# A change to a kernel

A Trainium2 kernel in raw Bass. Each change is traced through the code before it is run; then its result is given, and at the end why.

## The inputs

From the reference program:

~~~python
kernel_name = 'mk_xattn_seq_d2_seqx_r2_06daf4'
~~~

The reference program's inputs, by name, type and shape:

~~~text
x: float32 [8, 512, 1024]
ctx_2048: float32 [8, 512, 1024]
L0_xattn_Wq: float32 [64, 512]
L0_xattn_bq: float32 [64]
L0_xattn_Wk: float32 [64, 512]
L0_xattn_bk: float32 [64]
L0_xattn_Wv: float32 [512, 512]
L0_xattn_bv: float32 [512]
L1_xattn_theta_w: float32 [256, 512]
L1_xattn_theta_b: float32 [256]
L1_xattn_phi_w: float32 [256, 512]
L1_xattn_phi_b: float32 [256]
L1_xattn_g_w: float32 [256, 512]
L1_xattn_g_b: float32 [256]
L1_xattn_w_w: float32 [512, 256]
L1_xattn_w_b: float32 [512]
L1_xattn_bn_gamma: float32 [512]
L1_xattn_bn_beta: float32 [512]
L1_xattn_bn_mean: float32 [512]
L1_xattn_bn_var: float32 [512]
~~~

## The kernel

This version passes the check below.

~~~python
import concourse.bass as bass
from concourse import mybir
from contextlib import ExitStack
F = mybir.dt.float32
R = mybir.dt.float32r
ALU = mybir.AluOpType
ACT = mybir.ActivationFunctionType
AX = mybir.AxisListType
NB = 8
C = 512
N = 1024
CI = 256
EPS = 1e-5
HI, LO = 0, 1
PASSES = ((HI, HI), (HI, LO), (LO, HI))
PER = dict(
    k=2, q=2, S=8, T=8, M=8, B=2, g=36,
    t1k=1, t1q=1, khi=1, qhi=1, vhi=8, exp=8, pghi=8, Thi=8, mt1=1, mthi=1, Bhi=2,
    xhi=8, thhi=4, x2hi=4, x1hi=4,
    kf=1, qf=1, klo=2, qlo=1, gf=36, mx=8, rec=8, norm=8, Tlo=8, mtf=1, mtlo=1, Blo=2, x2lo=4, oa=8,
    pglo=8, xlo=8, x1lo=4,
)
G_V, G_PG, G_PV, G_TH, G_WY = 0, 8, 16, 24, 28
W_K, W_Q, W_V, W_PG, W_TH, W_O = range(6)
MM_COUNT = dict(k=8, q=8, v=12, S=4, pg=12, T=8, M=4, B=12, PV=12, th=12, wy=6)
def batch_steps():
    s = [("k", 0), ("k", 1), ("q", 0), ("q", 1), ("v", 0), ("k2",), ("v", 1), ("v", 2), ("q2",)]
    s += [("v", m) for m in range(3, 8)]
    s += [("S", 0), ("pg", 0), ("pg", 1), ("S", 1), ("T", 0), ("M", 0), ("pg", 2), ("S", 2), ("T", 1), ("M", 1),
          ("pg", 3), ("S", 3), ("T", 2), ("M", 2), ("pg", 4), ("S", 4), ("T", 3), ("M", 3), ("pg", 5), ("M", 4),
          ("pg", 6), ("M", 5), ("pg", 7), ("S", 5), ("T", 4), ("M", 6)]
    s += [("PV", 0, 0, 0), ("S", 6), ("T", 5), ("M", 7), ("PV", 0, 0, 1), ("S", 7), ("T", 6), ("PV", 0, 1, 0), ("B",),
          ("PV", 0, 1, 1), ("T", 7), ("PV", 0, 2, 0), ("PV", 0, 2, 1), ("PV", 0, 3, 0), ("PV", 0, 3, 1)]
    s += [("PV", 1, c, p) for c in range(4) for p in range(2)]
    s += [("x2", 0), ("th", 0, 0), ("x2", 1), ("th", 0, 1), ("x2", 2), ("th", 1, 0), ("x2", 3), ("th", 1, 1)]
    s += [("x1", 0), ("wy", 0, 0), ("x1", 1), ("wy", 0, 1), ("x1", 2), ("wy", 0, 2), ("x1", 3), ("wy", 0, 3)]
    s += [("wy", 1, o) for o in range(4)]
    return s
def start_steps():
    return [("w", W_K), ("x2", 0), ("x2", 1), ("x2", 2), ("x2", 3), ("w", W_Q), ("x1", 0),
            ("x1", 1), ("x1", 2), ("x1", 3), ("w", W_V)]
LATE = {("v", 2): [("w", W_PG)], ("v", 4): [("w", W_TH)], ("v", 5): [("w", W_O)], ("v", 6): [("consts",)]}
def all_steps():
    out = [(0, s) for s in start_steps()]
    for b in range(NB):
        for s in batch_steps():
            if b == 0 and s in LATE:
                out += [(0, w) for w in LATE[s]]
            if s[0] in ("x2", "x1"):
                if b + 1 < NB:
                    out.append((b + 1, s))
            else:
                out.append((b, s))
    return out
def xattn_kernel(nc, x, ctx2, wkT, wqT, wvT, wpgT, thT, woT, brow, cols, out):
    with ExitStack() as stack:
        def sem(name):
            return stack.enter_context(nc.semaphore(name))
        base = 16512
        def at(name, shape, dt, offset):
            return nc.alloc_sbuf_tensor_at(name, shape, dt, offset=offset)
        o = base
        wk = at("wk", [128, 4, 128], R, o); o += 2048
        wq = at("wq", [128, 4, 128], R, o); o += 2048
        wv = at("wv", [128, 2, 4, 512], R, o); o += 16384
        wpg = at("wpg", [128, 2, 4, 512], R, o); o += 16384
        wth = at("wth", [128, 2, 4, 256], R, o); o += 8192
        wo = at("wo", [128, 2, 2, 512], R, o); o += 8192
        br = at("br", [128, 512], F, o); o += 2048
        ident = at("ident", [128, 128], F, o); o += 512
        cl = at("cl", [128, 32], F, o); o += 128
        acol = at("acol", [128, 16], F, o); o += 64
        ecol = at("ecol", [128, 16], F, o); o += 64
        nmax = at("nmax", [128, 8], F, o); o += 32
        rsum = at("rsum", [128, 8], F, o); o += 32
        rec = at("rec", [128, 8], F, o); o += 32
        ra = o; o += 32768
        x1s = at("x1s", [128, 2, 4, 1024], R, ra)
        vT = at("vT", [128, 2, 8, 512], R, ra)
        rb = o; o += 32768
        x2s = at("x2s", [128, 2, 4, 1024], R, rb)
        pt1 = at("pt1", [128, 2, 8, 512], R, rb)
        rc = o; o += 32768
        pt0 = at("pt0", [128, 2, 8, 512], R, rc)
        xms1 = at("xms1", [128, 4, 2, 512], R, rc)
        th = at("th", [128, 2, 2, 1024], R, rc + 16384)
        wv_f = at("wv_f", [128, 4, 512], F, rc)
        wpg_f = at("wpg_f", [128, 4, 512], F, rc + 8192)
        wth_f = at("wth_f", [128, 4, 256], F, rc + 16384)
        wo_f = at("wo_f", [128, 2, 512], F, rc + 20480)
        wk_f = at("wk_f", [128, 4, 64], F, rc + 24576)
        wq_f = at("wq_f", [128, 4, 64], F, rc + 25600)
        rd = o; o += 16384
        xms0 = at("xms0", [128, 4, 2, 512], R, rd)
        pgs = [at(f"pgs{i}", [128, 2, 512], R, rd + 4096 * i) for i in range(2)]
        pgf = [at(f"pgf{i}", [128, 512], F, rd + 8192 + 2048 * i) for i in range(2)]
        mtf = at("mtf", [128, 2, 256], F, rd + 8192)
        mts = at("mts", [128, 2, 2, 256], R, rd + 12288)
        k1 = at("k1", [128, 1024], F, rd)
        kf = at("kf", [128, 1024], F, rd + 4096)
        q1 = at("q1", [128, 1024], F, rd + 8192)
        qf = at("qf", [128, 1024], F, rd + 12288)
        re = o; o += 20480
        st = [at(f"st{i}", [128, 1024], F, re + 4096 * i) for i in range(5)]
        P = [at(f"P{i}", [128, 1024], F, re + 4096 * i) for i in range(2)]
        qs = at("qs", [128, 1024], R, re + 8192)
        khi = at("khi", [128, 1024], R, re + 12288)
        klo = at("klo", [128, 1024], R, re + 16384)
        xr = [at(f"xr{i}", [128, 512], F, o + 2048 * i) for i in range(4)]; o += 8192
        bm = at("bm", [128, 2, 2, 512], R, o); o += 8192
        pS = stack.enter_context(nc.psum_tensor("pS", [128, 2, 512], F))
        pT = stack.enter_context(nc.psum_tensor("pT", [128, 2, 512], F))
        pG = [stack.enter_context(nc.psum_tensor(f"pG{i}", [128, 512], F)) for i in range(2)]
        pM = stack.enter_context(nc.psum_tensor("pM", [128, 2, 512], F))
        sems = {n: sem("s_" + n) for n in PER}
        s_wd = [sem(f"s_wd{i}") for i in range(6)]
        s_cd, s_bd = sem("s_cd"), sem("s_bd")
        s_whi, s_wlo = sem("s_whi"), sem("s_wlo")
        s_id, s_pw, s_cst = sem("s_id"), sem("s_pw"), sem("s_cst")
        s_x2d = [sem(f"s_x2d{c}") for c in range(4)]
        s_x1d = [sem(f"s_x1d{c}") for c in range(4)]
        s_xr = [sem(f"s_xr{i}") for i in range(4)]
        s_st = [sem(f"s_st{i}") for i in range(4)]
        def wait(eng, name, b, i=0):
            n = PER[name] * b + i + 1
            if n > 0:
                eng.wait_ge(sems[name], n)
        def done(ins, name):
            ins.then_inc(sems[name], 1)
        def st2(c):
            return st[c]
        def st1(c):
            return st[4] if c == 0 else st[c - 1]
        def xms(h):
            return xms1 if h else xms0
        def pt(h):
            return pt1 if h else pt0
        bv = lambda c: cl[:, c:c + 1]
        thb = lambda k: cl[:, 4 + k:5 + k]
        gain = lambda c: acol[:, c:c + 1]
        cst = lambda c: acol[:, 8 + c:9 + c]
        W_RAW = [wk_f, wq_f, wv_f, wpg_f, wth_f, wo_f]
        def w_split(i, part):
            if i == W_K:
                return wk[:, :, 64 * part:64 * part + 64]
            if i == W_Q:
                return wq[:, :, 64 * part:64 * part + 64]
            return [wv, wpg, wth, wo][i - 2][:, part, :, :]
        def bank_of(i):
            if i >= G_WY and i % 4 < 2:
                return pT[:, i % 4, :]
            return pG[i % 2][:, :]
        block = stack.enter_context(nc.Block())
        @block.sync
        def _(eng):
            def load_x2(b, c):
                eng.dma_start(st2(c)[:, :], ctx2[b, 128 * c:128 * c + 128, :]).then_inc(s_x2d[c], 16)
            def load_x1(b, c):
                if c >= 1:
                    wait(eng, "x2lo", b, c - 1)
                eng.dma_start(st1(c)[:, :], x[b, 128 * c:128 * c + 128, :]).then_inc(s_x1d[c], 16)
            def load_xr(b, u):
                if u < 4:
                    if b:
                        eng.wait_ge(s_st[u], 32 * b)
                else:
                    wait(eng, "xlo", b, u - 4)
                h, c = divmod(u, 4)
                eng.dma_start(xr[c][:, :], x[b, 128 * c:128 * c + 128, 512 * h:512 * h + 512]).then_inc(s_xr[c], 16)
            def load_w(i, src):
                eng.dma_start(W_RAW[i][:, :, :], src.rearrange("(c p) n -> p c n", p=128)).then_inc(s_wd[i], 16)
            load_w(W_K, wkT)
            for c in range(4):
                load_x2(0, c)
            eng.dma_start(cl[:, 0:28], cols).then_inc(s_cd, 16)
            load_w(W_Q, wqT)
            for c in range(4):
                load_x1(0, c)
            load_w(W_V, wvT)
            load_w(W_PG, wpgT)
            eng.dma_start(br[:, :], brow.partition_broadcast(128)).then_inc(s_bd, 16)
            load_w(W_TH, thT)
            load_w(W_O, woT)
            for b in range(NB):
                for u in range(7):
                    load_xr(b, u)
                if b + 1 < NB:
                    wait(eng, "T", b, 7)
                    for c in range(4):
                        load_x2(b + 1, c)
                    load_x1(b + 1, 0)
                load_xr(b, 7)
                if b + 1 < NB:
                    for c in range(1, 4):
                        load_x1(b + 1, c)
                for h in range(2):
                    for c in range(4):
                        wait(eng, "oa", b, 4 * h + c)
                        eng.dma_start(out[b, 128 * c:128 * c + 128, 512 * h:512 * h + 512], xr[c][:, :])\
                           .then_inc(s_st[c], 16)
            for c in range(4):
                eng.wait_ge(s_st[c], 32 * NB)
        @block.tensor
        def _(eng):
            mm = eng.matmul
            def g_bank(b, i):
                if i >= G_WY + 2:
                    wait(eng, "gf", b, i - 4)
                elif i >= G_WY:
                    wait(eng, "Tlo", b, 7)
                elif i >= 2:
                    wait(eng, "gf", b, i - 2)
                elif b:
                    wait(eng, "gf", b - 1, G_WY + 6 + i)
                return bank_of(i)
            def do_k(b, h):
                eng.wait_ge(s_wlo, W_K + 1)
                if h == 0 and b:
                    wait(eng, "exp", b - 1, 7)
                for c in range(4):
                    wait(eng, "x2lo", b, c)
                    for part in (HI, LO):
                        last = mm(pS[:, h, :], wk[:, c, :], x2s[:, part, c, 512 * h:512 * h + 512],
                                  start=(c == 0 and part == HI), stop=(c == 3 and part == LO))
                done(last, "k")
            def do_q(b, h):
                eng.wait_ge(s_wlo, W_Q + 1)
                if h == 0 and b:
                    wait(eng, "gf", b - 1, G_WY + 5)
                for c in range(4):
                    wait(eng, "x1lo", b, c)
                    for part in (HI, LO):
                        last = mm(pT[:, h, :], wq[:, c, :], x1s[:, part, c, 512 * h:512 * h + 512],
                                  start=(c == 0 and part == HI), stop=(c == 3 and part == LO))
                done(last, "q")
            def from_x2(b, m, i, w):
                bank = g_bank(b, i)
                for c in range(4):
                    for n, (l, r) in enumerate(PASSES):
                        last = mm(bank, x2s[:, l, c, 128 * m:128 * m + 128], w[:, r, c, :],
                                  start=(c == 0 and n == 0), stop=(c == 3 and n == 2))
                done(last, "g")
            def do_v(b, m):
                eng.wait_ge(s_wlo, W_V + 1)
                from_x2(b, m, G_V + m, wv)
            def do_pg(b, j):
                eng.wait_ge(s_wlo, W_PG + 1)
                from_x2(b, j, G_PG + j, wpg)
            def do_S(b, t):
                if t == 0:
                    wait(eng, "klo", b, 1)
                    wait(eng, "qlo", b)
                else:
                    wait(eng, "exp", b, t - 1)
                for h in range(2):
                    mm(pS[:, h, :], qs[:, 128 * t:128 * t + 128], khi[:, 512 * h:512 * h + 512],
                       start=True, stop=False)
                    last = mm(pS[:, h, :], qs[:, 128 * t:128 * t + 128], klo[:, 512 * h:512 * h + 512],
                              start=False, stop=True)
                done(last, "S")
            def do_T(b, t):
                eng.wait_ge(s_id, 2)
                wait(eng, "norm", b, t)
                if t:
                    wait(eng, "Tlo", b, t - 1)
                for m in range(8):
                    last = eng.transpose(pT[:, m // 4, 128 * (m % 4):128 * (m % 4) + 128],
                                         P[t % 2][:, 128 * m:128 * m + 128], ident[:, :])
                done(last, "T")
            def do_M(b, j):
                wait(eng, "pglo", b, j)
                if j == 0 and b:
                    wait(eng, "Blo", b - 1, 1)
                for ct in range(2):
                    g = pgs[j % 2][:, :, 256 + 128 * ct:256 + 128 * ct + 128]
                    mm(pM[:, ct, :], g[:, HI, :], pgs[j % 2][:, :, 0:256], start=(j == 0), stop=False)
                    last = mm(pM[:, ct, 0:256], g[:, LO, :], pgs[j % 2][:, HI, 0:256], start=False, stop=(j == 7))
                done(last, "M")
            def do_B(b):
                eng.wait_ge(s_wlo, W_O + 1)
                wait(eng, "mtlo", b)
                for k in range(2):
                    for ct in range(2):
                        for n, (l, r) in enumerate(PASSES):
                            last = mm(pM[:, k, :], mts[:, l, ct, 128 * k:128 * k + 128], wo[:, r, ct, :],
                                      start=(ct == 0 and n == 0), stop=(ct == 1 and n == 2))
                    done(last, "B")
            def do_PV(b, h, c, part):
                i = G_PV + 4 * h + c
                if part == 0:
                    bank = g_bank(b, i)
                    wait(eng, "Tlo", b, 4 * h + 3)
                bank = bank_of(i)
                for m in range(4 * part, 4 * part + 4):
                    for n, (l, r) in enumerate(PASSES):
                        last = mm(bank, vT[:, l, m, 128 * c:128 * c + 128], pt(h)[:, r, m, :],
                                  start=(m == 0 and n == 0), stop=(m == 7 and n == 2))
                if part == 1:
                    done(last, "g")
            def do_th(b, h, k):
                eng.wait_ge(s_wlo, W_TH + 1)
                bank = g_bank(b, G_TH + 2 * h + k)
                for c in range(4):
                    wait(eng, "xlo", b, 4 * h + c)
                    for n, (l, r) in enumerate(PASSES):
                        last = mm(bank, wth[:, l, c, 128 * k:128 * k + 128], xms(h)[:, c, r, :],
                                  start=(c == 0 and n == 0), stop=(c == 3 and n == 2))
                done(last, "g")
            def do_wy(b, h, c):
                bank = g_bank(b, G_WY + 4 * h + c)
                wait(eng, "gf", b, G_TH + 2 * h + 1)
                wait(eng, "Blo", b, 1)
                for k in range(2):
                    for n, (l, r) in enumerate(PASSES):
                        last = mm(bank, bm[:, l, k, 128 * c:128 * c + 128], th[:, r, k, 512 * h:512 * h + 512],
                                  start=(k == 0 and n == 0), stop=(k == 1 and n == 2))
                done(last, "g")
            do = dict(k=do_k, q=do_q, v=do_v, S=do_S, pg=do_pg, T=do_T, M=do_M, B=do_B, PV=do_PV, th=do_th, wy=do_wy)
            for b, s in all_steps():
                if s[0] in do:
                    do[s[0]](b, *s[1:])
        @block.scalar
        def _(eng):
            act = eng.activation
            def do_w(b, i):
                eng.wait_ge(s_wd[i], 16)
                act(w_split(i, HI), W_RAW[i][:, :, :], ACT.Copy).then_inc(s_whi, 1)
            def do_x2(b, c):
                eng.wait_ge(s_x2d[c], 16 * (b + 1))
                if b:
                    wait(eng, "g", b - 1, G_PV + 7)
                done(act(x2s[:, HI, c, :], st2(c)[:, :], ACT.Copy), "x2hi")
            def do_x1(b, c):
                eng.wait_ge(s_x1d[c], 16 * (b + 1))
                if b:
                    wait(eng, "g", b - 1, G_PV + 7)
                done(act(x1s[:, HI, c, :], st1(c)[:, :], ACT.Copy), "x1hi")
            def do_k(b, h):
                if h == 0:
                    return
                wait(eng, "k", b, 1)
                if b:
                    wait(eng, "oa", b - 1, 3)
                done(act(k1[0:64, :], pS[64:128, :, :], ACT.Copy), "t1k")
            def do_q(b, h):
                if h == 0:
                    return
                wait(eng, "q", b, 1)
                done(act(q1[0:64, :], pT[64:128, :, :], ACT.Copy), "t1q")
            def do_k2(b):
                wait(eng, "kf", b)
                wait(eng, "x2lo", b, 3)
                act(khi[0:64, :], kf[0:64, :], ACT.Copy)
                done(act(khi[64:128, :], kf[0:64, :], ACT.Copy), "khi")
            def do_q2(b):
                wait(eng, "qf", b)
                done(act(qs[0:64, :], qf[0:64, :], ACT.Copy), "qhi")
            def do_v(b, m):
                wait(eng, "g", b, G_V + m)
                done(act(vT[:, HI, m, :], bank_of(G_V + m), ACT.Copy), "vhi")
            def do_S(b, t):
                wait(eng, "mx", b, t)
                if t >= 2:
                    wait(eng, "T", b, t - 2)
                done(act(P[t % 2][:, :], pS[:, :, :], ACT.Exp, bias=nmax[:, t:t + 1],
                         accum_out=rsum[:, t:t + 1]), "exp")
            def do_pg(b, j):
                wait(eng, "gf", b, G_PG + j)
                if j >= 2:
                    wait(eng, "M", b, j - 2)
                done(act(pgs[j % 2][:, HI, :], pgf[j % 2][:, :], ACT.Copy), "pghi")
            def do_T(b, t):
                wait(eng, "T", b, t)
                if t == 0 and b:
                    wait(eng, "oa", b - 1, 7)
                n = 128 * (t % 4)
                done(act(pt(t // 4)[:, HI, :, n:n + 128], pT[:, :, :].rearrange("p h (m n) -> p (h m) n", n=128),
                         ACT.Copy), "Thi")
            def do_M(b, j):
                if j < 7:
                    return
                wait(eng, "M", b, 7)
                wait(eng, "pglo", b, 7)
                done(act(mtf[:, :, :], pM[:, :, 256:512], ACT.Copy, scale=1.0 / N), "mt1")
                wait(eng, "mtf", b)
                done(act(mts[:, HI, :, :], mtf[:, :, :], ACT.Copy), "mthi")
            def do_B(b):
                for k in range(2):
                    wait(eng, "B", b, k)
                    done(act(bm[:, HI, k, :], pM[:, k, :], ACT.Copy), "Bhi")
            def do_PV(b, h, c, part):
                if part == 0:
                    return
                wait(eng, "gf", b, G_PV + 4 * h + c)
                done(act(xms(h)[:, c, HI, :], xr[c][:, :], ACT.Copy), "xhi")
            def do_th(b, h, k):
                i = G_TH + 2 * h + k
                wait(eng, "g", b, i)
                if b == 0 and h == 0 and k == 0:
                    eng.wait_ge(s_cd, 16)
                done(act(th[:, HI, k, 512 * h:512 * h + 512], bank_of(i), ACT.Identity, bias=thb(k)), "thhi")
            do = dict(w=do_w, x2=do_x2, x1=do_x1, k=do_k, q=do_q, k2=do_k2, q2=do_q2, v=do_v, S=do_S, pg=do_pg, T=do_T, M=do_M, B=do_B,
                      PV=do_PV, th=do_th)
            for b, s in all_steps():
                if s[0] in do:
                    do[s[0]](b, *s[1:])
        @block.vector
        def _(eng):
            tt = eng.tensor_tensor
            stt = eng.scalar_tensor_tensor
            def do_w(b, i):
                eng.wait_ge(s_whi, i + 1)
                tt(w_split(i, LO), W_RAW[i][:, :, :], w_split(i, HI).bitcast(F), ALU.subtract).then_inc(s_wlo, 1)
            def do_consts(b):
                eng.wait_ge(s_cd, 16)
                eng.wait_ge(s_pw, 2)
                tt(acol[:, 4:8], cl[:, 22:26], cl[:, 14:18], ALU.subtract).then_inc(s_cst, 1)
                tt(acol[:, 0:4], acol[:, 0:4], cl[:, 6:10], ALU.mult).then_inc(s_cst, 1)
                eng.wait_ge(s_cst, 2)
                tt(acol[:, 4:8], acol[:, 4:8], acol[:, 0:4], ALU.mult).then_inc(s_cst, 1)
                eng.wait_ge(s_cst, 3)
                tt(acol[:, 8:12], acol[:, 4:8], cl[:, 10:14], ALU.add).then_inc(s_cst, 1)
                eng.wait_ge(s_cst, 4)
            def do_x2(b, c):
                wait(eng, "x2hi", b, c)
                done(tt(x2s[:, LO, c, :], st2(c)[:, :], x2s[:, HI, c, :].bitcast(F), ALU.subtract), "x2lo")
            def do_x1(b, c):
                if b == 0:
                    wait(eng, "x1hi", b, c)
                    done(tt(x1s[:, LO, c, :], st1(c)[:, :], x1s[:, HI, c, :].bitcast(F), ALU.subtract), "x1lo")
            def do_k(b, h):
                if h == 0:
                    return
                if b == 0:
                    eng.wait_ge(s_cd, 16)
                wait(eng, "t1k", b)
                done(stt(out=kf[0:64, :], in0=pS[0:64, :, :], scalar=cl[0:64, 27:28], in1=k1[0:64, :],
                         op0=ALU.add, op1=ALU.add), "kf")
            def do_q(b, h):
                if h == 0:
                    return
                wait(eng, "t1q", b)
                done(stt(out=qf[0:64, :], in0=pT[0:64, :, :], scalar=cl[0:64, 26:27], in1=q1[0:64, :],
                         op0=ALU.add, op1=ALU.add), "qf")
            def do_k2(b):
                wait(eng, "khi", b)
                wait(eng, "x1lo", b, 0)
                done(tt(klo[0:64, :], kf[0:64, :], khi[0:64, :].bitcast(F), ALU.subtract), "klo")
                wait(eng, "klo", b, 0)
                done(eng.tensor_copy(klo[64:128, :], klo[0:64, :].bitcast(F)), "klo")
            def do_q2(b):
                wait(eng, "qhi", b)
                done(tt(qs[64:128, :], qf[0:64, :], qs[0:64, :].bitcast(F), ALU.subtract), "qlo")
            def do_v(b, m):
                wait(eng, "vhi", b, m)
                done(tt(vT[:, LO, m, :], bank_of(G_V + m), vT[:, HI, m, :].bitcast(F), ALU.subtract), "gf")
            def do_S(b, t):
                wait(eng, "S", b, t)
                done(eng.tensor_reduce(nmax[:, t:t + 1], pS[:, :, :], AX.XY, ALU.max, negate=True), "mx")
                wait(eng, "exp", b, t)
                done(eng.reciprocal(rec[:, t:t + 1], rsum[:, t:t + 1]), "rec")
                wait(eng, "rec", b, t)
                done(eng.tensor_scalar(P[t % 2][:, :], P[t % 2][:, :], rec[:, t:t + 1], None, ALU.mult), "norm")
            def do_pg(b, j):
                wait(eng, "g", b, G_PG + j)
                if b == 0 and j == 0:
                    eng.wait_ge(s_bd, 16)
                if j >= 2:
                    wait(eng, "pglo", b, j - 2)
                done(tt(pgf[j % 2][:, :], bank_of(G_PG + j), br[:, :], ALU.add), "gf")
            def do_T(b, t):
                wait(eng, "Thi", b, t)
                n = 128 * (t % 4)
                done(tt(pt(t // 4)[:, LO, :, n:n + 128], pT[:, :, :].rearrange("p h (m n) -> p (h m) n", n=128),
                        pt(t // 4)[:, HI, :, n:n + 128].bitcast(F), ALU.subtract), "Tlo")
            def do_M(b, j):
                if j < 7:
                    return
                wait(eng, "mt1", b)
                done(stt(out=mtf[:, :, :], in0=pM[:, :, 0:256], scalar=1.0 / N, in1=mtf[:, :, :],
                         op0=ALU.mult, op1=ALU.add), "mtf")
                wait(eng, "mthi", b)
                done(tt(mts[:, LO, :, :], mtf[:, :, :], mts[:, HI, :, :].bitcast(F), ALU.subtract), "mtlo")
            def do_B(b):
                for k in range(2):
                    wait(eng, "Bhi", b, k)
                    done(tt(bm[:, LO, k, :], pM[:, k, :], bm[:, HI, k, :].bitcast(F), ALU.subtract), "Blo")
            def do_PV(b, h, c, part):
                if part == 0:
                    return
                i = G_PV + 4 * h + c
                wait(eng, "g", b, i)
                eng.wait_ge(s_xr[c], 16 * (2 * b + h + 1))
                done(stt(out=xr[c][:, :], in0=bank_of(i), scalar=bv(c), in1=xr[c][:, :],
                         op0=ALU.add, op1=ALU.add), "gf")
            def do_th(b, h, k):
                i = G_TH + 2 * h + k
                wait(eng, "thhi", b, 2 * h + k)
                done(stt(out=th[:, LO, k, 512 * h:512 * h + 512], in0=bank_of(i), scalar=thb(k),
                         in1=th[:, HI, k, 512 * h:512 * h + 512].bitcast(F), op0=ALU.add, op1=ALU.subtract), "gf")
            def do_wy(b, h, c):
                i = G_WY + 4 * h + c
                wait(eng, "g", b, i)
                if h == 0:
                    wait(eng, "xlo", b, 4 + c)
                else:
                    eng.wait_ge(s_st[c], 16 * (2 * b + 1))
                done(stt(out=xr[c][:, :], in0=bank_of(i), scalar=gain(c), in1=xms(h)[:, c, LO, :].bitcast(F),
                         op0=ALU.mult, op1=ALU.add), "gf")
                wait(eng, "gf", b, i)
                done(stt(out=xr[c][:, :], in0=xr[c][:, :], scalar=cst(c), in1=xms(h)[:, c, HI, :].bitcast(F),
                         op0=ALU.add, op1=ALU.add), "oa")
            do = dict(w=do_w, consts=do_consts, x2=do_x2, x1=do_x1, k=do_k, q=do_q, k2=do_k2, q2=do_q2, v=do_v, S=do_S, pg=do_pg, T=do_T, M=do_M,
                      B=do_B, PV=do_PV, th=do_th, wy=do_wy)
            for b, s in all_steps():
                if s[0] in do:
                    do[s[0]](b, *s[1:])
        @block.gpsimd
        def _(eng):
            tt = eng.tensor_tensor
            def do_x1(b, c):
                if b == 0:
                    return
                wait(eng, "x1hi", b, c)
                done(tt(x1s[:, LO, c, :], st1(c)[:, :], x1s[:, HI, c, :].bitcast(F), ALU.subtract), "x1lo")
            def do_pg(b, j):
                wait(eng, "pghi", b, j)
                done(tt(pgs[j % 2][:, LO, :], pgf[j % 2][:, :], pgs[j % 2][:, HI, :].bitcast(F), ALU.subtract),
                     "pglo")
            def do_PV(b, h, c, part):
                if part == 0:
                    return
                wait(eng, "xhi", b, 4 * h + c)
                done(tt(xms(h)[:, c, LO, :], xr[c][:, :], xms(h)[:, c, HI, :].bitcast(F), ALU.subtract), "xlo")
            do = dict(x1=do_x1, pg=do_pg, PV=do_PV)
            eng.memset(ident[:, :], 0.0).then_inc(s_id, 1)
            eng.wait_ge(s_id, 1)
            eng.affine_select(out=ident[:, :], in_=ident[:, :], compare_op=ALU.not_equal, fill=1.0, base=0,
                              pattern=[[-1, 128]], channel_multiplier=1).then_inc(s_id, 1)
            eng.memset(ecol[:, 4:8], -0.5).then_inc(s_id, 1)
            eng.wait_ge(s_cd, 16)
            eng.tensor_scalar(ecol[:, 0:4], cl[:, 18:22], EPS, None, ALU.add).then_inc(s_pw, 1)
            eng.wait_ge(s_pw, 1)
            eng.wait_ge(s_id, 3)
            tt(acol[:, 0:4], ecol[:, 0:4], ecol[:, 4:8], ALU.pow).then_inc(s_pw, 1)
            for b, s in all_steps():
                if s[0] in do:
                    do[s[0]](b, *s[1:])
def kernel(**inputs):
    import numpy as _np
    import concourse.bacc as _bacc
    from concourse import mybir as _mybir
    from concourse.bass_utils import run_bass_kernel_spmd as _run
    a = {k: _np.asarray(v) for k, v in inputs.items()}
    def columns(v, n):
        return v.reshape(n, 128).T
    laid = {
        "x": a["x"],
        "ctx2": a["ctx_2048"],
        "wkT": a["L0_xattn_Wk"].T,
        "wqT": a["L0_xattn_Wq"].T,
        "wvT": a["L0_xattn_Wv"].T,
        "wpgT": _np.concatenate([a["L1_xattn_phi_w"].T, a["L1_xattn_g_w"].T], axis=1),
        "thT": a["L1_xattn_theta_w"].T,
        "woT": a["L1_xattn_w_w"].T,
        "brow": _np.concatenate([a["L1_xattn_phi_b"], a["L1_xattn_g_b"]]),
        "cols": _np.concatenate(
            [columns(a["L0_xattn_bv"], 4), columns(a["L1_xattn_theta_b"], 2), columns(a["L1_xattn_bn_gamma"], 4),
             columns(a["L1_xattn_bn_beta"], 4), columns(a["L1_xattn_bn_mean"], 4), columns(a["L1_xattn_bn_var"], 4),
             columns(a["L1_xattn_w_b"], 4)]
            + [_np.concatenate([a[n], a[n]]).reshape(128, 1) for n in ("L0_xattn_bq", "L0_xattn_bk")], axis=1),
    }
    nc = _bacc.Bacc("TRN2", target_bir_lowering=False, num_devices=1)
    arrays, args = {}, []
    for name, v in laid.items():
        v = _np.ascontiguousarray(v)
        arrays[f"in_{name}_dram"] = v
        args.append(nc.dram_tensor(f"in_{name}_dram", v.shape, _mybir.dt.from_np(v.dtype), kind="ExternalInput").ap())
    args.append(nc.dram_tensor("out_0_dram", (8, 512, 1024), _mybir.dt.float32, kind="ExternalOutput").ap())
    xattn_kernel(nc, *args)
    r = _run(nc, [arrays], core_ids=[0])
    return r.results[0]["out_0_dram"]
~~~

## The check

Each version is built for the chip and then run in the instruction-level simulator with its race detector on. The run must end, and the outputs must be finite and agree with the reference within bounds. A version can fail by a data race, a semaphore race, a deadlock, NaN or inf, wrong values, a read of memory that it has not written, or a refusal by the build. The simulator fills memory that was never written with NaN and refuses most reads of bytes that still belong to an earlier tile. The race detector takes semaphore waits and drains, with what follows from them, as order. Queue order serves between TensorE's matmuls and transposes, except in the row-tile case below; on another engine it does not order a compute instruction's write after an earlier compute instruction's read, whatever the distance. It also counts as data races, when nothing orders them, two engines on one PSUM bank and 32-partition quadrant, reads included; two matmuls from different row tiles of one tiling mode into one bank and quadrant; and two Pool instructions in which different Q7 cores both read or both write the same 16 partitions, the cores being counted from each operand's start partition. A wait on an engine's compute instruction covers its earlier compute instructions. Most reads of SBUF or PSUM bytes last written under another tensor's name are refused, padding included.

## Change 1, to the kernel above

~~~diff
--- before.py
+++ after.py
@@ -21,36 +21,38 @@
     pglo=8, xlo=8, x1lo=4,
 )
 G_V, G_PG, G_PV, G_TH, G_WY = 0, 8, 16, 24, 28
-W_K, W_Q, W_V, W_PG, W_TH, W_O = range(6)
+W_K, W_V, W_Q, W_PG, W_TH, W_O = 0, 1, 5, 6, 7, 8
 MM_COUNT = dict(k=8, q=8, v=12, S=4, pg=12, T=8, M=4, B=12, PV=12, th=12, wy=6)
-def batch_steps():
-    s = [("k", 0), ("k", 1), ("q", 0), ("q", 1), ("v", 0), ("k2",), ("v", 1), ("v", 2), ("q2",)]
-    s += [("v", m) for m in range(3, 8)]
+def batch_steps(b):
+    if b == 0:
+        s = [("k", 0), ("k", 1), ("w", W_Q), ("v", 0), ("k2",), ("x1", 0), ("v", 1), ("x1", 1), ("x1", 2), ("v", 2),
+             ("x1", 3), ("v", 3), ("q", 0), ("q", 1), ("w", W_PG), ("v", 4), ("q2",), ("v", 5), ("w", W_TH), ("v", 6),
+             ("w", W_O), ("v", 7), ("consts",)]
+    else:
+        s = [("k", 0), ("k", 1), ("q", 0), ("q", 1), ("v", 0), ("k2",), ("v", 1), ("v", 2), ("q2",)]
+        s += [("v", m) for m in range(3, 8)]
     s += [("S", 0), ("pg", 0), ("pg", 1), ("S", 1), ("T", 0), ("M", 0), ("pg", 2), ("S", 2), ("T", 1), ("M", 1),
           ("pg", 3), ("S", 3), ("T", 2), ("M", 2), ("pg", 4), ("S", 4), ("T", 3), ("M", 3), ("pg", 5), ("M", 4),
           ("pg", 6), ("M", 5), ("pg", 7), ("S", 5), ("T", 4), ("M", 6)]
     s += [("PV", 0, 0, 0), ("S", 6), ("T", 5), ("M", 7), ("PV", 0, 0, 1), ("S", 7), ("T", 6), ("PV", 0, 1, 0), ("B",),
           ("PV", 0, 1, 1), ("T", 7), ("PV", 0, 2, 0), ("PV", 0, 2, 1), ("PV", 0, 3, 0), ("PV", 0, 3, 1)]
     s += [("PV", 1, c, p) for c in range(4) for p in range(2)]
-    s += [("x2", 0), ("th", 0, 0), ("x2", 1), ("th", 0, 1), ("x2", 2), ("th", 1, 0), ("x2", 3), ("th", 1, 1)]
-    s += [("x1", 0), ("wy", 0, 0), ("x1", 1), ("wy", 0, 1), ("x1", 2), ("wy", 0, 2), ("x1", 3), ("wy", 0, 3)]
+    s += [("next x2", 0), ("th", 0, 0), ("next x2", 1), ("th", 0, 1), ("next x2", 2), ("th", 1, 0), ("next x2", 3),
+          ("th", 1, 1)]
+    s += [("next x1", 0), ("wy", 0, 0), ("next x1", 1), ("wy", 0, 1), ("next x1", 2), ("wy", 0, 2), ("next x1", 3),
+          ("wy", 0, 3)]
     s += [("wy", 1, o) for o in range(4)]
     return s
 def start_steps():
-    return [("w", W_K), ("x2", 0), ("x2", 1), ("x2", 2), ("x2", 3), ("w", W_Q), ("x1", 0),
-            ("x1", 1), ("x1", 2), ("x1", 3), ("w", W_V)]
-LATE = {("v", 2): [("w", W_PG)], ("v", 4): [("w", W_TH)], ("v", 5): [("w", W_O)], ("v", 6): [("consts",)]}
+    return [("w", W_K)] + [("x2", c) for c in range(4)] + [("w", W_V + c) for c in range(4)]
 def all_steps():
     out = [(0, s) for s in start_steps()]
     for b in range(NB):
-        for s in batch_steps():
-            if b == 0 and s in LATE:
-                out += [(0, w) for w in LATE[s]]
-            if s[0] in ("x2", "x1"):
-                if b + 1 < NB:
-                    out.append((b + 1, s))
-            else:
+        for s in batch_steps(b):
+            if not s[0].startswith("next"):
                 out.append((b, s))
+            elif b + 1 < NB:
+                out.append((b + 1, (s[0][5:], s[1])))
     return out
 def xattn_kernel(nc, x, ctx2, wkT, wqT, wvT, wpgT, thT, woT, brow, cols, out):
     with ExitStack() as stack:
@@ -75,7 +77,7 @@
         rsum = at("rsum", [128, 8], F, o); o += 32
         rec = at("rec", [128, 8], F, o); o += 32
         ra = o; o += 32768
-        x1s = at("x1s", [128, 2, 4, 1024], R, ra)
+        x1s_next = at("x1s", [128, 2, 4, 1024], R, ra)
         vT = at("vT", [128, 2, 8, 512], R, ra)
         rb = o; o += 32768
         x2s = at("x2s", [128, 2, 4, 1024], R, rb)
@@ -84,12 +86,10 @@
         pt0 = at("pt0", [128, 2, 8, 512], R, rc)
         xms1 = at("xms1", [128, 4, 2, 512], R, rc)
         th = at("th", [128, 2, 2, 1024], R, rc + 16384)
-        wv_f = at("wv_f", [128, 4, 512], F, rc)
-        wpg_f = at("wpg_f", [128, 4, 512], F, rc + 8192)
-        wth_f = at("wth_f", [128, 4, 256], F, rc + 16384)
-        wo_f = at("wo_f", [128, 2, 512], F, rc + 20480)
-        wk_f = at("wk_f", [128, 4, 64], F, rc + 24576)
-        wq_f = at("wq_f", [128, 4, 64], F, rc + 25600)
+        x1s_first = at("x1s_first", [128, 2, 4, 1024], R, rc)
+        wv_f = at("wv_f", [128, 4, 512], F, ra)
+        wk_f = at("wk_f", [128, 4, 64], F, ra + 8192)
+        wq_f = at("wq_f", [128, 4, 64], F, ra + 30720)
         rd = o; o += 16384
         xms0 = at("xms0", [128, 4, 2, 512], R, rd)
         pgs = [at(f"pgs{i}", [128, 2, 512], R, rd + 4096 * i) for i in range(2)]
@@ -106,14 +106,17 @@
         qs = at("qs", [128, 1024], R, re + 8192)
         khi = at("khi", [128, 1024], R, re + 12288)
         klo = at("klo", [128, 1024], R, re + 16384)
-        xr = [at(f"xr{i}", [128, 512], F, o + 2048 * i) for i in range(4)]; o += 8192
-        bm = at("bm", [128, 2, 2, 512], R, o); o += 8192
+        xr = [at(f"xr{i}", [128, 512], F, o + 2048 * i) for i in range(4)]
+        wth_f = at("wth_f", [128, 4, 256], F, o)
+        wo_f = at("wo_f", [128, 2, 512], F, o + 4096); o += 8192
+        bm = at("bm", [128, 2, 2, 512], R, o)
+        wpg_f = at("wpg_f", [128, 4, 512], F, o); o += 8192
         pS = stack.enter_context(nc.psum_tensor("pS", [128, 2, 512], F))
         pT = stack.enter_context(nc.psum_tensor("pT", [128, 2, 512], F))
         pG = [stack.enter_context(nc.psum_tensor(f"pG{i}", [128, 512], F)) for i in range(2)]
         pM = stack.enter_context(nc.psum_tensor("pM", [128, 2, 512], F))
         sems = {n: sem("s_" + n) for n in PER}
-        s_wd = [sem(f"s_wd{i}") for i in range(6)]
+        s_wd = [sem(f"s_wd{i}") for i in range(9)]
         s_cd, s_bd = sem("s_cd"), sem("s_bd")
         s_whi, s_wlo = sem("s_whi"), sem("s_wlo")
         s_id, s_pw, s_cst = sem("s_id"), sem("s_pw"), sem("s_cst")
@@ -139,13 +142,18 @@
         thb = lambda k: cl[:, 4 + k:5 + k]
         gain = lambda c: acol[:, c:c + 1]
         cst = lambda c: acol[:, 8 + c:9 + c]
-        W_RAW = [wk_f, wq_f, wv_f, wpg_f, wth_f, wo_f]
+        W_RAW = [wk_f[:, :, :]] + [wv_f[:, c, :] for c in range(4)]
+        W_RAW += [w[:, :, :] for w in (wq_f, wpg_f, wth_f, wo_f)]
+        def x1s(b):
+            return x1s_next if b else x1s_first
         def w_split(i, part):
             if i == W_K:
                 return wk[:, :, 64 * part:64 * part + 64]
             if i == W_Q:
                 return wq[:, :, 64 * part:64 * part + 64]
-            return [wv, wpg, wth, wo][i - 2][:, part, :, :]
+            if i < W_Q:
+                return wv[:, part, i - W_V, :]
+            return {W_PG: wpg, W_TH: wth, W_O: wo}[i][:, part, :, :]
         def bank_of(i):
             if i >= G_WY and i % 4 < 2:
                 return pT[:, i % 4, :]
@@ -168,19 +176,21 @@
                 h, c = divmod(u, 4)
                 eng.dma_start(xr[c][:, :], x[b, 128 * c:128 * c + 128, 512 * h:512 * h + 512]).then_inc(s_xr[c], 16)
             def load_w(i, src):
-                eng.dma_start(W_RAW[i][:, :, :], src.rearrange("(c p) n -> p c n", p=128)).then_inc(s_wd[i], 16)
+                eng.dma_start(W_RAW[i], src.rearrange("(c p) n -> p c n", p=128)).then_inc(s_wd[i], 16)
             load_w(W_K, wkT)
             for c in range(4):
                 load_x2(0, c)
+            for c in range(4):
+                eng.dma_start(W_RAW[W_V + c], wvT[128 * c:128 * c + 128, :]).then_inc(s_wd[W_V + c], 16)
             eng.dma_start(cl[:, 0:28], cols).then_inc(s_cd, 16)
             load_w(W_Q, wqT)
             for c in range(4):
                 load_x1(0, c)
-            load_w(W_V, wvT)
             load_w(W_PG, wpgT)
             eng.dma_start(br[:, :], brow.partition_broadcast(128)).then_inc(s_bd, 16)
             load_w(W_TH, thT)
             load_w(W_O, woT)
+            eng.wait_ge(s_wlo, W_O + 1)
             for b in range(NB):
                 for u in range(7):
                     load_xr(b, u)
@@ -230,7 +240,7 @@
                 for c in range(4):
                     wait(eng, "x1lo", b, c)
                     for part in (HI, LO):
-                        last = mm(pT[:, h, :], wq[:, c, :], x1s[:, part, c, 512 * h:512 * h + 512],
+                        last = mm(pT[:, h, :], wq[:, c, :], x1s(b)[:, part, c, 512 * h:512 * h + 512],
                                   start=(c == 0 and part == HI), stop=(c == 3 and part == LO))
                 done(last, "q")
             def from_x2(b, m, i, w):
@@ -241,7 +251,7 @@
                                   start=(c == 0 and n == 0), stop=(c == 3 and n == 2))
                 done(last, "g")
             def do_v(b, m):
-                eng.wait_ge(s_wlo, W_V + 1)
+                eng.wait_ge(s_wlo, W_V + 4)
                 from_x2(b, m, G_V + m, wv)
             def do_pg(b, j):
                 eng.wait_ge(s_wlo, W_PG + 1)
@@ -324,7 +334,7 @@
             act = eng.activation
             def do_w(b, i):
                 eng.wait_ge(s_wd[i], 16)
-                act(w_split(i, HI), W_RAW[i][:, :, :], ACT.Copy).then_inc(s_whi, 1)
+                act(w_split(i, HI), W_RAW[i], ACT.Copy).then_inc(s_whi, 1)
             def do_x2(b, c):
                 eng.wait_ge(s_x2d[c], 16 * (b + 1))
                 if b:
@@ -334,7 +344,7 @@
                 eng.wait_ge(s_x1d[c], 16 * (b + 1))
                 if b:
                     wait(eng, "g", b - 1, G_PV + 7)
-                done(act(x1s[:, HI, c, :], st1(c)[:, :], ACT.Copy), "x1hi")
+                done(act(x1s(b)[:, HI, c, :], st1(c)[:, :], ACT.Copy), "x1hi")
             def do_k(b, h):
                 if h == 0:
                     return
@@ -410,7 +420,7 @@
             stt = eng.scalar_tensor_tensor
             def do_w(b, i):
                 eng.wait_ge(s_whi, i + 1)
-                tt(w_split(i, LO), W_RAW[i][:, :, :], w_split(i, HI).bitcast(F), ALU.subtract).then_inc(s_wlo, 1)
+                tt(w_split(i, LO), W_RAW[i], w_split(i, HI).bitcast(F), ALU.subtract).then_inc(s_wlo, 1)
             def do_consts(b):
                 eng.wait_ge(s_cd, 16)
                 eng.wait_ge(s_pw, 2)
@@ -427,7 +437,7 @@
             def do_x1(b, c):
                 if b == 0:
                     wait(eng, "x1hi", b, c)
-                    done(tt(x1s[:, LO, c, :], st1(c)[:, :], x1s[:, HI, c, :].bitcast(F), ALU.subtract), "x1lo")
+                    done(tt(x1s(b)[:, LO, c, :], st1(c)[:, :], x1s(b)[:, HI, c, :].bitcast(F), ALU.subtract), "x1lo")
             def do_k(b, h):
                 if h == 0:
                     return
@@ -522,7 +532,7 @@
                 if b == 0:
                     return
                 wait(eng, "x1hi", b, c)
-                done(tt(x1s[:, LO, c, :], st1(c)[:, :], x1s[:, HI, c, :].bitcast(F), ALU.subtract), "x1lo")
+                done(tt(x1s(b)[:, LO, c, :], st1(c)[:, :], x1s(b)[:, HI, c, :].bitcast(F), ALU.subtract), "x1lo")
             def do_pg(b, j):
                 wait(eng, "pghi", b, j)
                 done(tt(pgs[j % 2][:, LO, :], pgf[j % 2][:, :], pgs[j % 2][:, HI, :].bitcast(F), ALU.subtract),
~~~

### Trace

1. The hunks, in order.
   - Step lists: W_K=0, W_V=1 (four slots, 1 to 4), W_Q=5, W_PG=6, W_TH=7, W_O=8. Batch 0 gets its own list with `w` and `x1` steps inside it; later batches keep the old list; prefetch steps become `next x2`/`next x1`.
   - `ra`: `x1s` becomes `x1s_next`; `wv_f`, `wk_f`, `wq_f` move here.
   - `rc`: the raw weights leave; `x1s_first` enters.
   - `xr` gets the aliases `wth_f`, `wo_f`; `bm` gets `wpg_f`.
   - `s_wd` grows from 6 to 9 semaphores.
   - `W_RAW` now holds access patterns, `x1s(b)` chooses a buffer, and `w_split` indexes `wv` by chunk.
   - Sync: four `wvT` chunk loads, and `eng.wait_ge(s_wlo, W_O + 1)` before the xr loads.
   - PE: `x1s(b)` and the wait `W_V + 4`. Scalar, Vector and Pool: the new operands.

2. Weight counting. The order of `w` steps is 0 in the start list, then 1, 2, 3, 4, then in batch 0 W_Q=5, W_PG=6, W_TH=7, W_O=8. Vector's `eng.wait_ge(s_whi, i + 1)` and PE's `s_wlo` waits rely on step order equal to index order. `do_v` waits for 5, which is K plus four V chunks; `do_q` waits for 6; `do_B` waits for 9. The counts agree.

3. Shapes. `W_RAW[W_V + c]` is `wv_f[:, c, :]`, [128, 512], loaded from `wvT[128*c:128*c+128, :]`. `w_split` gives `wv[:, part, i - W_V, :]`, also [128, 512]. `wth_f` is 4·256·4 = 4096 bytes and `wo_f` is 2·512·4 = 4096, filling the 8192 of `xr`. `wpg_f` is 8192, equal to `bm`. `x1s_first` is 2·4·1024·4 = 32768, exactly `rc`. No region grows.

4. `ra` aliases. Could `vT` overwrite raw weights still being read? `vT[:, HI, m]` sits at ra+2048m, so m=0..3 cover `wv_f` and m=4 covers `wk_f`. Scalar writes them after `wait(eng, "g", b, G_V + m)`; PE's matmul waited for `s_wlo` 5, incremented by Vector after its reads, which followed Scalar's. `wq_f` at 30720 = 16384 + 7·2048 is `vT[:, LO, 7]`. Vector writes that in ("v", 7), after its ("q", 1), whose `t1q` wait follows PE's q, which waited for `s_wlo` 6. Closed by that chain.

5. `rc`, `xr` and `bm`. `pt0` is first written after T 0, which PE issues after q, and a wait on T covers the earlier matmuls reading `x1s_first`. The xr loads follow `s_wlo` 9, after the last raw read of `wth_f` and `wo_f`. `bm` is written after B, which waits for 9. These are ordered by design, provided that the program gets that far.

6. The staging tiles. `st1(0)` is st[4], at re+16384, the bytes of `klo`; `st1(c)` for c=1..3 is st[0..2], and st[2] holds `qs`. Because `klo` overlays the staged x1 chunk 0, Vector's unchanged `do_k2` holds this wait:
   `wait(eng, "khi", b)` / `wait(eng, "x1lo", b, 0)` / then `done(tt(klo[0:64, :], ...), "klo")`.
   The question is whether x1lo can reach 1 before Vector passes ("k2",) of batch 0, now that the x1 steps have moved.

7. Vector's list by hand. Start: w 0, x2 0..3, w 1..4. Batch 0: ("k", 0) returns, ("k", 1), ("w", 5), ("v", 0), ("k2",), and only then ("x1", 0). The start list contains no x1 step any longer; before the change it had all four.
   PER["x1lo"] is 4, so the wait is for 4·0 + 0 + 1 = 1.
   The incrementers of x1lo are two. Vector's `do_x1` has `if b == 0:` and then `done(..., "x1lo")`. Pool's `do_x1` has `if b == 0: return`. Pool's increments for batch 1 come from `next x1`, at the end of its batch 0 list, behind its pg and PV work.

8. Could Pool's batch 1 increment release Vector? Pool's first batch 0 step waits for `pghi` 1, which needs Scalar's `do_pg`, which waits for the gf of pg 0, which Vector produces later than k2. So it cannot. Vector waits at k2 for an increment that its own next step would issue.

9. Is the wait reached? Vector's `t1k` needs PE's k 1, which needs x2lo 4 and `s_wlo` 1: available. W_Q needs the `wq_f` load, issued by sync with no prior wait: available. v 0 needs `vhi`, from Scalar after PE's v 0 with `s_wlo` 5: available. Scalar's `do_k2` needs `kf` and x2lo 4, so khi reaches 1. Vector passes the khi wait and stops at x1lo >= 1.

10. How the others end. PE issues v 1 (bank 1, free in batch 0) and v 2, which needs the gf of v 0, present. Its v 3 needs the gf of v 1, which Vector never issues. Scalar completes x1hi 1 to 4 and v 2, then stops at v 3. Sync waits for `s_wlo` 9 with 6 reached. Pool waits for `pghi`. No engine can move.

11. Could something be met before the stall? The DMAs that run before it land in bytes with no earlier reader: `ra`, `cl`, `xr`, `bm` and `br`. The exception is st, where `load_x1` for c>=1 waits `x2lo` c-1, after both reads of that st tile. Scalar's `khi` write over st[3] follows x2lo 4. Scalar's x1hi writes into `x1s_first` touch bytes with no prior user. PSUM: `pG[0]` is read by Scalar, then Vector after vhi, and PE's v 2 follows gf. `wv_f` against `vT` was closed in step 4. No earlier race, and no illegal operand in the new access patterns.

12. Forecast. The placement of ("k2",) before ("x1", 0) in the batch 0 list collides with Vector's retained `wait(eng, "x1lo", b, 0)`. The increment sits later on the same in-order queue, so the stall is certain on every schedule. The alias changes close. The expected first failure is a deadlock.

Verdict before the run: it deadlocks (chance of passing: 2 in 100).

### Result

The version deadlocked.

~~~text
DeadlockException: Deadlock detected!
simulate(): machine quiescent with 65 timeline(s) still parked — deadlock:
  core 0 I-129: parked on SemWait { wait: SyncWait { sync_type: semaphore, id: 151, ant_name: Some("s_wlo"), wait_mode: sem_ge_imm, wait_value: Some(9), wait_reg: None }, receive_overhead_ns: 0 }
  core 0 I-539: parked on SemWait { wait: SyncWait { sync_type: semaphore, id: 126, ant_name: Some("s_gf"), wait_mode: sem_ge_imm, wait_value: Some(2), wait_reg: None }, receive_overhead_ns: 29 }
  core 0 I-7013: parked on SemWait { wait: SyncWait { sync_type: semaphore, id: 106, ant_name: Some("s_g"), wait_mode: sem_ge_imm, wait_value: Some(4), wait_reg: None }, receive_overhead_ns: 8 }
~~~

## Trying a fix

Step 7 found this fault. `s_wlo` >= 9 is Sync's, `s_gf` >= 2 is PE's at v 3, and `s_g` >= 4 is Scalar's at v 3, all behind Vector's k2. Since `klo` overlays st[4], where x1 chunk 0 stages, its wait must stay; and while Vector itself makes that increment, ("x1", 0) must precede ("k2",).

~~~diff
--- before.py
+++ after.py
@@ -26,5 +26,5 @@
 def batch_steps(b):
     if b == 0:
-        s = [("k", 0), ("k", 1), ("w", W_Q), ("v", 0), ("k2",), ("x1", 0), ("v", 1), ("x1", 1), ("x1", 2), ("v", 2),
+        s = [("k", 0), ("k", 1), ("w", W_Q), ("v", 0), ("x1", 0), ("k2",), ("v", 1), ("x1", 1), ("x1", 2), ("v", 2),
              ("x1", 3), ("v", 3), ("q", 0), ("q", 1), ("w", W_PG), ("v", 4), ("q2",), ("v", 5), ("w", W_TH), ("v", 6),
              ("w", W_O), ("v", 7), ("consts",)]
~~~

Vector now issues x1lo 1 before its k2 wait. That step needs only x1hi 1, and chunk 0's load into st[4] has no wait. The other x1 chunks stage in st[0..2], which k2 does not write. Counts and space totals stay. The remaining risk is an alias fault in `ra`, `rc`, `xr` or `bm` that the stall hid; the waits on g, t1q, T and `s_wlo` 9 appear to cover those. Chance of passing: 92 in 100.

The patched version passed the check.

The pass confirms that the inverted order was the fault, and the later waits and aliases ran clean; the patched version was not run on a chip. The patch cures the fault. It gives up `k2` ahead of chunk 0's split: Scalar and Vector now reach `k2` after that chunk's load. The cause's second "must" holds only while chunk 0 stages in st[4]; staging it in another tile, with the waits that tile needs, is another place for a cure.

## Why change 1 failed

A wait must not stand ahead of its only usable increment on one in-order queue. The rule comes from the code; the Trainium skill's hang page lists unsatisfiable waits as a cause and its TensorE page calls VectorE's queue strict FIFO, so a chip would hang too (not run). In the original kernel the four x1 steps in `start_steps` preceded `k2`. Dropping the wait alone would have let `klo` overwrite staged x1 chunk 0 before it was split.

The trace in hindsight. Steps 6 to 9 decided it, and they hold: the retained x1lo wait, its only usable increment behind it, and the proof that the wait is reached. Step 10's stops of Sync, PE and Scalar match the three lines printed; the lines for Vector and Pool are not printed. Recounted, six `w` steps finish before the stall (indices 0 to 5), `wq_f` starts at 16384 + 7·2048 = 30720 within `ra`, and `x1s_first` is 32768 bytes. The first run exercised nothing after the stall; the patched version keeps the aliases of steps 4 and 5 and passed.

To carry over. When steps are reordered in a list that several engines walk, check each wait left in a moved-past step: the increments that it needs must not sit later on the same in-order queue, nor on another queue behind a wait that this queue has yet to satisfy. If the wait guards aliased bytes, as here `klo` over st[4], either the step that makes the increment goes back in front of the wait, or the increment comes from another queue that is not held behind this wait, or one of the two overlapping tiles must move before the wait can go.
